# A change to a kernel

A Trainium2 kernel in raw Bass. Each change is traced through the code before it is run; then its result is given, and at the end why.

## The inputs

From the reference program:

~~~python
kernel_name = 'mk_vit_tower_d1_tok_img256_r4_9300f0'
~~~

The reference program's inputs, by name, type and shape:

~~~text
x: float32 [4, 1, 1024, 64]
L0_tok_d_gamma_batched: float32 [1024, 1024]
L0_tok_Wq: float32 [64, 64]
L0_tok_bq: float32 [64]
L0_tok_Wk: float32 [64, 64]
L0_tok_bk: float32 [64]
L0_tok_Wv: float32 [64, 64]
L0_tok_bv: float32 [64]
L0_tok_Wo: float32 [64, 64]
L0_tok_bo: float32 [64]
L0_tok_prelu_a: float32 []
L0_attn_Wx: float32 [64, 128]
L0_attn_bx: float32 [128]
L0_attn_Wbc: float32 [64, 256]
L0_attn_bbc: float32 [256]
L0_attn_Wd: float32 [64, 128]
L0_attn_bd: float32 [128]
L0_attn_Wy: float32 [128, 64]
L0_attn_by: float32 [64]
L0_ffn_gate_w: float32 [64, 16]
L0_ffn_gate_b: float32 [16]
L0_ffn_w1: float32 [16, 64, 128]
L0_ffn_w2: float32 [16, 64, 128]
L0_ffn_w3: float32 [16, 128, 64]
~~~

## The kernel

This version passes the check below. Parts that the changes do not touch are left out, as marked.

~~~python
from contextlib import ExitStack
import concourse.bass as bass
from concourse import mybir
F32 = mybir.dt.float32
F32R = mybir.dt.float32r
BF16 = mybir.dt.bfloat16
I32 = mybir.dt.int32
ALU = mybir.AluOpType
ACT = mybir.ActivationFunctionType
AX_X = mybir.AxisListType.X
PE_ENGINE = mybir.EngineType.PE
P = 128
NB, T, D = 4, 1024, 64
CH = 128
NE, HID = 16, 128
HALVES, UNITS = 2, 4
BH = NB // HALVES
CW = T // 2
JT = T // P
UT = BH * CW // P
HT = 2 * UT
STEPS = JT
BLOCKS = BH * T * 2 // P + NE
GB = 4
GROUPS = BLOCKS // GB
EPS = 1e-5
# ... lines 27 to 36 stand in the diff
        def sem(name):
            return ctx.enter_context(nc.semaphore(name))
        slots_dram = [nc.dram_tensor(f"slots{h}", [BLOCKS * P, 2 * D], F32).ap() for h in range(HALVES)]
        results_dram = [nc.dram_tensor(f"results{h}", [BLOCKS * P, D], F32).ap() for h in range(HALVES)]
        x_raw = sb("x_raw", [P, NB * T])
# ... lines 42 to 45 left out
        mixed = sb("mixed", [P, 2, BH, CW])
        ret = sb("ret", [P, CW])
        h = sb("h", [P, HALVES, HT, D])
        centered = sb("centered", [P, 2, UT, D])
        squares = sb("squares", [P, 2, UT, D])
# ... lines 51 to 53 left out
        ssm_rows = sb("ssm_rows", [P, UT, 2 * D])
        ffn_rows = sb("ffn_rows", [P, HALVES, HT, 2 * D])
        ssm_in = sb("ssm_in", [P, BH, CW], F32R)
        gate_in = sb("gate_in", [P, BH, CW], F32R)
        keep = sb("keep", [P, 2, CW])
        take = sb("take", [P, 2, CW])
        xb = sb("xb", [P, 2, CW])
        cb = sb("cb", [P, 2, CW])
        drive = take
        state = sb("state", [P, BH, 2, CW])
        read = cb
# ... lines 65 to 75 stand in the diff
        ones = sb("ones", [P, P], BF16)
        rank_of = sb("rank_of", [P, NE])
        not_first = sb("not_first", [P, NE, HT])
        ones16 = sb("ones16", [P, NE])
        block_no = sb("block_no", [1, BLOCKS])
        iota_i = sb("iota_i", [P, BLOCKS], I32)
        zeros = sb("zeros", [P, 256])
# ... lines 83 to 92 stand in the diff
        n_blocks = sb("n_blocks", [P, NE])
        blocks_to = sb("blocks_to", [P, NE])
        first_slot = sb("first_slot", [P, NE])
# ... lines 96 to 102 stand in the diff
        expd = sb("expd", [P, HALVES, HT])
        den = sb("den", [P, HALVES, HT])
        weight = sb("weight", [P, HALVES, HT, 2])
# ... lines 106 to 113 left out
        res = over_dg(4 * wide, narrow, D)
        w3_sb = place[:, 4 * wide + narrow:4 * wide + narrow + NE * D]
# ... lines 116 to 128 stand in the diff
        consts_pool = sem("consts_pool")
        consts = sem("consts")
        w_split_hi, w_split = sem("w_split_hi"), sem("w_split")
# ... lines 132 to 137 stand in the diff
        var_done = [sem("var1"), sem("var2")]
        std_done = [sem("std1"), sem("std2")]
        norm_done = [sem("norm1"), sem("norm2")]
        high_done = [sem("high1"), sem("high2")]
        rows_done = [sem("rows1"), sem("rows2")]
        turned = [sem("turned1"), sem("turned2")]
        in_done = [sem("in1"), sem("in2")]
        db_done, xc_done, sig_done, b_read = sem("db_done"), sem("xc_done"), sem("sig_done"), sem("b_read")
        xb_done, cb_done = sem("xb_done"), sem("cb_done")
        u_done, scan_done, read_done = sem("u_done"), sem("scan_done"), sem("read_done")
        wy_done, h2_done = sem("wy_done"), sem("h2_done")
        gate_done, logits_done = sem("gate_done"), sem("logits_done")
        chosen_done, count_done, count_read = sem("chosen_done"), sem("count_done"), sem("count_read")
        slot_done, owner_done, diff_done, exp_done = sem("slot_done"), sem("owner_done"), sem("diff_done"), sem("exp_done")
        w12_hi_done, w12_lo_done = sem("w12_hi_done"), sem("w12_lo_done")
# ... lines 153 to 155 left out
        hid_done, silu_done, act_done = sem("hid_done"), sem("silu_done"), sem("act_done")
        aturned, ain_done = sem("aturned"), sem("ain_done")
        res_done, res_read = sem("res_done"), sem("res_read")
        stored = [sem("stored0"), sem("stored1")]
        gathered = [sem(f"gathered{i}") for i in range(HALVES * COMBINES)]
        combined = sem("combined")
        out_done = sem("out_done")
        dve_step = sem("dve_step")
# ... lines 164 to 183 stand in the diff
                    sp.dma_start(dg[:, th, 2 * jj:2 * jj + 2, :],
# ... lines 185 to 191 stand in the diff
            sp.wait_ge(consts, 1)
            for hh in range(HALVES):
                flat = slots_dram[hh].rearrange("(p a z c) e -> p a z (c e)", p=P, a=ZEROINGS, c=2)
# ... lines 195 to 202 stand in the diff
                n = hh * GROUPS + g
                if g == 0:
                    sp.wait_ge(scattered[hh], 16 * 2 * HT)
                if n >= 2:
                    sp.wait_ge(sturned, n - 1)
# ... lines 208 to 233 left out
        def _(pool):
            n = [0]
            def link(ins):
                n[0] += 1
                ins.then_inc(consts_pool, 1)
                pool.wait_ge(consts_pool, n[0])
# ... lines 240 to 252 left out
            link(pool.iota(iota_i[:, :], [[1, BLOCKS]], 0, 0))
            pool.tensor_copy(block_no[:, :], iota_i[0:1, :]).then_inc(consts, 1)
            pool.wait_ge(scores_done, UNITS * STEPS)
# ... lines 256 to 262 stand in the diff
                pool.wait_ge(slot_done, hh + 1)
                for i in range(HT):
# ... lines 265 to 268 left out
            def gather(hh):
                n0 = hh * GROUPS
                for s in range(2):
# ... lines 272 to 277 stand in the diff
                            pool.indirect_dma_start(
                                out=back_v[:, hh, i, k, :], out_offset=None, in_=results_dram[hh],
                                in_offset=bass.IndirectOffsetOnAxis(ap=slot_i[:, hh, i, k:k + 1], axis=0)
# ... lines 281 to 286 left out
        def _(s):
            def projections(hh):
                for use in range(2, 10):
                    b, kind, th = (use - 2) // 4, (use - 2) % 4 // 2, use % 2
                    s.wait_ge(proj_done, 10 * hh + use + 1)
                    dst = qk[:, hh, 1 if kind == 0 else 0, b * T + th * CW:b * T + (th + 1) * CW]
                    s.activation(dst, ring[:, use % 4, :], ACT.Identity,
                                 bias=vec[:, (BK if kind == 0 else BQ):(BK if kind == 0 else BQ) + 1]).then_inc(proj_high, 1)
            def norm_squares(which, u):
                s.wait_ge(center[which], u + 1)
                if u >= 1:
                    s.wait_ge(var_done[which], u)
                s.activation(squares[:, which], centered[:, which], ACT.Square).then_inc(squared[which], 1)
            def norm_std(which, u):
                s.wait_ge(var_done[which], u + 1)
                s.activation(stats[:, which, 3, :], stats[:, which, 2, :], ACT.Sqrt, scale=1.0 / D,
                             bias=eps[:, 0:1]).then_inc(std_done[which], 1)
            def rows_of(which, u):
                hh, c = unit_of(u)
                return ssm_rows[:, :, :] if which == 0 else ffn_rows[:, hh, c * UT:(c + 1) * UT, :]
            def norm_high(which, u):
# ... lines 308 to 313 stand in the diff
                for b in range(BH):
                    s.wait_ge(turned[which], 2 * u + b + 1)
                    if u >= 1:
                        if which == 0:
                            s.wait_ge(xc_done, 2 * u)
                        else:
                            s.wait_ge(gate_done, u)
                    s.activation(dst[:, b, :], (bank6, bank7)[b][:, :], ACT.Copy).then_inc(in_done[which], 1)
            def sigmoids(u, b):
                w = 2 * u + b
                s.wait_ge(db_done, w + 1)
                if w >= 2:
# ... lines 326 to 331 stand in the diff
                if w >= 2:
                    s.wait_ge(u_done, w - 1)
                    s.wait_ge(wy_done, u)
# ... lines 335 to 341 stand in the diff
                    if b == BH:
                        s.wait_ge(proj_done, 10)
                    c = b % BH * T
                    s.activation(x_parts[:, c:c + T], x_raw[:, b * T:(b + 1) * T], ACT.Copy).then_inc(x_high, 1)
            x_highs(0)
# ... lines 347 to 393 stand in the diff
                    s.wait_ge(hid_done, n - 1)
                s.activation(slots_t[:, n % 2].rearrange("p n c -> p (n c)"), ring[:, 0, :], ACT.Copy).then_inc(sin_done, 1)
# ... lines 396 to 415 left out
        def _(pe):
            def split_product(dst, moving, lo_col, n, last=True):
# ... lines 418 to 424 stand in the diff
                    if use >= 4:
                        pe.wait_ge(proj_free, 10 * hh + use - 3)
                    if use < 2:
                        b = use
                        pe.wait_ge(x_split, hh * BH + b + 1)
                        for j in range(JT):
                            x0 = b * T + j * P
                            for part, w in enumerate((w_hi, w_lo)):
                                mm = pe.matmul(ring[:, use, j * D:(j + 1) * D], x_parts[:, x0:x0 + P],
# ... lines 434 to 439 left out
            def scores(u, j):
                m = u * STEPS + j
                hh, th = unit_of(u)
                if j == 0:
                    pe.wait_ge(proj_free, 10 * hh + 10)
                if m >= 2:
                    pe.wait_ge(mixed_done, m - 1)
                for b in range(BH):
                    for part in range(2):
                        mm = pe.matmul(ring[:, 2 * (m % 2) + b, :], qk[:, hh, 1 + part, b * T + j * P:b * T + (j + 1) * P],
                                       qk[:, hh, 0, b * T + th * CW:b * T + (th + 1) * CW],
                                       start=part == 0, stop=part == 1)
                mm.then_inc(scores_done, 1)
            def pv(u, j):
                m = u * STEPS + j
                hh, th = unit_of(u)
                pe.wait_ge(mixed_done, m + 1)
                if j == 0 and u >= 1:
                    pe.wait_ge(ret_done, u)
                for b in range(BH):
# ... lines 460 to 487 stand in the diff
                    mm.then_inc(turned[which], 1)
            def delta_and_b(u, b):
                w = 2 * u + b
                pe.wait_ge(in_done[0], 2 * u + 2)
# ... lines 492 to 513 stand in the diff
                    mm = pe.matmul(bank5[:, i * D:(i + 1) * D], read[:, b, t * P:(t + 1) * P], wy_sb[:, :],
# ... lines 515 to 566 stand in the diff
                pe.wait_ge(ld_slots[n % 2], 16 * (n // 2 + 1))
                if n >= 1:
                    pe.wait_ge(sin_done, n)
                for k in range(GB):
                    mm = pe.transpose(ring[:, 0, k * P:(k + 1) * P], slots[:, n % 2, k, :], ident[:, :])
                mm.then_inc(sturned, 1)
# ... lines 573 to 619 left out
        def _(dve):
            steps = [0]
            def link(ins):
                steps[0] += 1
                ins.then_inc(dve_step, 1)
                dve.wait_ge(dve_step, steps[0])
            def row_of(c0, n, shape):
                return row[:, c0:c0 + n].unsqueeze(1).broadcast_to(shape)
            def x_lows(hh):
                for b in range(hh * BH, (hh + 1) * BH):
                    dve.wait_ge(x_high, b + 1)
                    c = slice(b % BH * T, (b % BH + 1) * T)
                    dve.tensor_tensor(x_parts[D:P, c], x_raw[D:P, b * T:(b + 1) * T], x_parts[D:P, c],
                                      ALU.subtract).then_inc(x_split, 1)
# ... lines 634 to 648 left out
            def mix_step(u, j):
                m = u * STEPS + j
                hh, th = unit_of(u)
                if u < 2 and j % 2 == 0:
                    dve.wait_ge(load_of_dg(th, j), 16)
                dve.wait_ge(scores_done, m + 1)
                if m >= 2:
                    dve.wait_ge(pv_done, m - 1)
                dve.tensor_tensor(mixed[:, m % 2], ring[:, 2 * (m % 2):2 * (m % 2) + 2, :],
                                  dg[:, th, j, :].unsqueeze(1).broadcast_to([P, BH, CW]), ALU.mult).then_inc(mixed_done, 1)
            def unit_h(u):
                hh, c = unit_of(u)
                return h[:, hh, c * UT:(c + 1) * UT, :]
# ... lines 662 to 672 stand in the diff
                hu = unit_h(u)
                link(dve.tensor_reduce(stats[:, which, 0, :], hu, AX_X, ALU.add))
                link(dve.tensor_scalar(stats[:, which, 1, :], stats[:, which, 0, :], -1.0 / D, None, ALU.mult))
                dve.tensor_tensor(centered[:, which], hu, stats[:, which, 1, :].unsqueeze(2).broadcast_to([P, UT, D]),
                                  ALU.add).then_inc(center[which], 1)
# ... lines 678 to 680 left out
            def norm_scale(which, u):
# ... lines 682 to 685 left out
                dve.tensor_tensor(normed[:, which], centered[:, which],
                                  stats[:, which, 4, :].unsqueeze(2).broadcast_to([P, UT, D]), ALU.mult).then_inc(norm_done[which], 1)
            def norm_low(which, u):
                hh, c = unit_of(u)
# ... lines 690 to 703 stand in the diff
                dve.wait_ge(u_done, w + 1)
                start = 0.0 if c == 0 else state[:, b, 0, CW - 1:CW]
                dve.tensor_tensor_scan(state[:, b, c, :], keep[:, w % 2, :], drive[:, w % 2, :], start,
                                       ALU.mult, ALU.add).then_inc(scan_done, 1)
                dve.wait_ge(scan_done, w + 1)
                dve.wait_ge(cb_done, w + 1)
                dve.tensor_tensor(read[:, b, :], state[:, b, c, :], cb[:, w % 2, :], ALU.mult).then_inc(read_done, 1)
            def residual(u):
                hu = unit_h(u)
                dve.wait_ge(wy_done, u + 1)
                dve.tensor_tensor(hu, bank5[:, :].rearrange("p (i d) -> p i d", d=D), hu, ALU.add).then_inc(h2_done, 1)
                dve.wait_ge(h2_done, u + 1)
                link(dve.tensor_tensor(hu, hu, row_of(RY, D, [P, UT, D]), ALU.add))
# ... lines 717 to 725 stand in the diff
                dve.wait_ge(logits_done, 2 * hh + 2)
                for k in range(2):
                    link(dve.tensor_reduce(best[:, hh, k, :], lg, AX_X, ALU.max))
# ... lines 729 to 732 left out
                    if k == 0:
                        link(dve.scalar_tensor_tensor(out=lg, in0=top[:, 0], scalar=-3e38, in1=lg,
                                                      op0=ALU.mult, op1=ALU.add))
                dve.tensor_tensor(chosen[:, :, :], top[:, 0], top[:, 1], ALU.add).then_inc(chosen_done, 1)
                dve.tensor_tensor(diff[:, hh, :], best[:, hh, 1, :], best[:, hh, 0, :], ALU.subtract).then_inc(diff_done, 1)
                dve.wait_ge(count_done, hh + 1)
                in_tile = bank5[:, HT * NE:2 * HT * NE].rearrange("p (i e) -> p e i", e=NE)
                link(dve.tensor_copy(counts[:, :, :], in_tile))
                link(dve.tensor_tensor_scan(counts_to[:, :, :].rearrange("p e i -> p (e i)"),
# ... lines 742 to 758 left out
            def owners(hh):
                link(dve.tensor_tensor(owner[:, :, :], blocks_to[0:1, :].unsqueeze(1).broadcast_to([1, BLOCKS, NE]),
                                       block_no[:, :].unsqueeze(2).broadcast_to([1, BLOCKS, NE]), ALU.is_le))
                link(dve.tensor_reduce(owner_f[:, :], owner[:, :, :], AX_X, ALU.add))
                link(dve.tensor_scalar(owner_f[:, :], owner_f[:, :], float(NE - 1), None, ALU.min))
                dve.tensor_copy(owner_i[:, hh, :], owner_f[:, :]).then_inc(owner_done, 1)
            def weights(hh):
                dve.wait_ge(exp_done, hh + 1)
                link(dve.tensor_scalar(den[:, hh, :], expd[:, hh, :], 1.0, None, ALU.add))
# ... lines 768 to 818 stand in the diff
                dve.wait_ge(silu_done, n + 1)
# ... lines 820 to 822 left out
                dve.tensor_tensor(act[:, n % 2], h2, silu[:, n % 2], ALU.mult).then_inc(act_done, 1)
# ... lines 824 to 842 left out
def kernel(**inputs):
# ... lines 844 to 846 left out
    def a(name):
        return np.asarray(inputs[name])
    def both(m):
        return np.concatenate([m, m], axis=0)
# ... lines 851 to 867 stand in the diff
    nc = bacc.Bacc("TRN2", target_bir_lowering=False, num_devices=1)
# ... lines 869 to 873 left out
~~~

## The check

Each version is built for the chip and then run in the instruction-level simulator with its race detector on. The run must end, and the outputs must be finite and agree with the reference within bounds. A version can fail by a data race, a semaphore race, a deadlock, NaN or inf, wrong values, a read of memory that it has not written, or a refusal by the build. The simulator fills memory that was never written with NaN and refuses most reads of bytes that still belong to an earlier tile.

## Change 1, to the kernel above

~~~diff
--- before.py
+++ after.py
@@ -27,10 +27,21 @@
 ZEROINGS = 4
 LAST_TILES = 4
 COMBINES = HT // LAST_TILES
-Q0, K0, V0, X0, B0, C0, D0, G0, WCOLS = 0, 128, 256, 320, 448, 576, 704, 832, 848
+Q0, K0, X0, B0, C0, D0, G0, V0, WCOLS = 0, 128, 256, 384, 512, 640, 768, 784, 848
 BQ, BK, BX, BB, BC, BD, PRELU, NVEC = 0, 1, 2, 3, 4, 5, 6, 7
-RV, RO, RY, RG, NROW = 0, 64, 128, 192, 208
-def build_layer(nc, xT, dgT, wproj, vecs, rows, wo, wy, w12, w3, out):
+RO, RY, RG, RV, NROW = 0, 64, 128, 144, 208
+VW, VB, VO, VCOLS = 0, 128, 256, 320
+K_NORM1 = 2
+K_TURN1 = 6
+K_SSM = 7
+K_OUT = 12
+K_NORM2 = 13
+K_TURN2 = 19
+K_GATE = 20
+K_ROUTE = 21
+SLOTS = UNITS * STEPS + K_ROUTE + 2
+W12_SLOTS = [33, 34, 36, 38]
+def build_layer(nc, xT, dgT, wproj, vecs, rows, wvo, wy, w12, w3, out):
     with ExitStack() as ctx:
         def sb(name, shape, dt=F32):
             return ctx.enter_context(nc.sbuf_tensor(name, shape, dt))
@@ -65,11 +76,11 @@
         w_raw = mixed[:, :, :, :].rearrange("p a b n -> p (a b n)")[:, 0:WCOLS]
         w_hi = sb("w_hi", [P, WCOLS], F32R)
         w_lo = sb("w_lo", [P, WCOLS], F32R)
+        gate_w = sb("gate_w", [P, 2 * NE], F32R)
         vec = sb("vec", [P, NVEC])
         neg_bd = sb("neg_bd", [P, 1])
         eps = sb("eps", [P, 1])
         row = sb("row", [P, NROW])
-        wo_sb = sb("wo_sb", [P, D])
         wy_sb = sb("wy_sb", [P, D])
         ident = sb("ident", [P, P])
         before = sb("before", [P, P], BF16)
@@ -83,10 +94,9 @@
         logits = sb("logits", [P, HT, NE])
         best = sb("best", [P, HALVES, 2, HT])
         top = sb("top", [P, 2, HT, NE])
-        spare = [buf[:, 1].rearrange("p i d -> p (i d)") for buf in (centered, squares)]
-        r_a, slot = (spare[1][:, k * HT * NE:(k + 1) * HT * NE].rearrange("p (i e) -> p i e", e=NE) for k in range(2))
-        counts, counts_to = (spare[0][:, k * HT * NE:(k + 1) * HT * NE].rearrange("p (e i) -> p e i", i=HT)
-                             for k in range(2))
+        r_a, slot = (x_raw[:, k * HT * NE:(k + 1) * HT * NE].rearrange("p (i e) -> p i e", e=NE) for k in range(2))
+        counts, counts_to = (x_raw[:, k * HT * NE:(k + 1) * HT * NE].rearrange("p (e i) -> p e i", i=HT)
+                             for k in range(2, 4))
         r_b = sb("r_b", [P, HT])
         chosen = sb("chosen", [P, HT, NE], BF16)
         n_int = sb("n_int", [P, NE], I32)
@@ -96,7 +106,7 @@
         offset = counts_to
         slot_f = sb("slot_f", [P, HT, 2])
         slot_i = sb("slot_i", [P, HALVES, HT, 2], I32)
-        owner = centered[0:1].rearrange("p a i d -> p (a i d)")[:, 0:BLOCKS * NE].rearrange("p (n e) -> p n e", e=NE)
+        owner = x_raw[0:1, 4 * HT * NE:4 * HT * NE + BLOCKS * NE].rearrange("p (n e) -> p n e", e=NE)
         owner_f = sb("owner_f", [1, BLOCKS])
         owner_i = sb("owner_i", [1, HALVES, BLOCKS], I32)
         diff = sb("diff", [P, HALVES, HT])
@@ -116,13 +126,17 @@
         slots_t = qk[:, 0, 2, 0:wide].rearrange("p (s n c) -> p s n c", s=2, c=P)
         w12_hi = qk[:, 0, 0:2, :].rearrange("p a n -> p (a n)")
         w12_lo = qk[:, 1, 0:2, :].rearrange("p a n -> p (a n)")
+        w12_stage = x_raw[:, BH * T:NB * T].rearrange("p (s n) -> p s n", s=2)
         back_v = x_raw[:, :].rearrange("p (h i k d) -> p h i k d", h=HALVES, k=2, d=D)
+        wvo_sb = mixed[0:D, 1, 1, 0:VCOLS]
+        bb = ssm_rows[:, :, :].rearrange("p i c -> p (i c)").rearrange("p (s n) -> p s n", s=2)
         ring = ctx.enter_context(nc.psum_tensor("ring", [P, 4, CW], F32))
         acc = ctx.enter_context(nc.psum_tensor("acc", [P, CW], F32))
         bank5 = ctx.enter_context(nc.psum_tensor("bank5", [P, CW], F32))
         bank6 = ctx.enter_context(nc.psum_tensor("bank6", [P, CW], F32))
         bank7 = ctx.enter_context(nc.psum_tensor("bank7", [P, CW], F32))
-        ld_w, ld_vec, ld_wo, ld_wy, ld_w3, ld_w12 = (sem(f"ld_{n}") for n in ("w", "vec", "wo", "wy", "w3", "w12"))
+        ld_w, ld_vec, ld_wo, ld_wy, ld_w3 = (sem(f"ld_{n}") for n in ("w", "vec", "wo", "wy", "w3"))
+        ld_w12 = [sem(f"ld_w12_{i}") for i in range(4)]
         ld_x = [sem(f"ld_x{i}") for i in range(NB)]
         ld_dg = [sem(f"ld_dg{i}") for i in range(8)]
         zeroed = sem("zeroed")
@@ -132,6 +146,8 @@
         x_high, x_split = sem("x_high"), sem("x_split")
         proj_done, proj_high, proj_free = sem("proj_done"), sem("proj_high"), sem("proj_free")
         scores_done, mixed_done, pv_done, ret_done = sem("scores_done"), sem("mixed_done"), sem("pv_done"), sem("ret_done")
+        gate_w_done = sem("gate_w_done")
+        vo_done, bb_done, b_done = sem("vo_done"), sem("bb_done"), sem("b_done")
         y_done, y_read = sem("y_done"), sem("y_read")
         center = [sem("center1"), sem("center2")]
         squared = [sem("squared1"), sem("squared2")]
@@ -164,20 +180,18 @@
         block = ctx.enter_context(nc.Block())
         def unit_of(u):
             return u // 2, u % 2
-        def cycle(g):
-            return (g if g < UNITS else None, g - 1 if 0 <= g - 1 < UNITS else None,
-                    g - 2 if 0 <= g - 2 < UNITS else None)
         def load_of_dg(th, j):
             return ld_dg[4 * th + j // 2]
         @block.sync
         def _(sp):
-            sp.dma_start(w_raw[:, :], wproj).then_inc(ld_w, 16)
-            sp.dma_start(vec[:, :], vecs).then_inc(ld_vec, 16)
-            sp.dma_start(row[:, :], rows).then_inc(ld_vec, 16)
+            sp.dma_start(w_raw[:, 0:V0], wproj).then_inc(ld_w, 16)
+            sp.dma_start(wvo_sb, wvo).then_inc(ld_wo, 16)
             def load_x(b):
                 for r in (0, D):
                     sp.dma_start(x_raw[r:r + D, b * T:(b + 1) * T], xT[b]).then_inc(ld_x[b], 16)
             load_x(0)
+            sp.dma_start(vec[:, :], vecs).then_inc(ld_vec, 16)
+            sp.dma_start(row[:, 0:RV], rows).then_inc(ld_vec, 16)
             load_x(1)
             for th in range(2):
                 for jj in range(4):
@@ -185,7 +199,6 @@
                                  dgT[2 * jj * P:(2 * jj + 2) * P, th * CW:(th + 1) * CW]
                                  .rearrange("(a p) t -> p a t", p=P)).then_inc(ld_dg[4 * th + jj], 16)
                 if th == 0:
-                    sp.dma_start(wo_sb[:, :], wo).then_inc(ld_wo, 16)
                     sp.dma_start(wy_sb[:, :], wy).then_inc(ld_wy, 16)
                     load_x(2)
                     load_x(3)
@@ -195,8 +208,11 @@
                 for i in range(ZEROINGS):
                     sp.dma_start(flat[:, i], zeros[:, :].unsqueeze(1).broadcast_to([P, flat.shape[2], 256])).then_inc(zeroed, 16)
             sp.wait_ge(x_split, NB)
-            for r in (0, D):
-                sp.dma_start(x_raw[r:r + D, :], w12).then_inc(ld_w12, 16)
+            for i in range(4):
+                if i >= 2:
+                    sp.wait_ge(w12_lo_done, i - 1)
+                for r in (0, D):
+                    sp.dma_start(w12_stage[r:r + D, i % 2, :], w12[:, i * 1024:(i + 1) * 1024]).then_inc(ld_w12[i], 16)
             sp.wait_ge(mixed_done, UNITS * STEPS)
             sp.dma_start(w3_sb[:, :], w3).then_inc(ld_w3, 16)
             def load_slots(hh, g):
@@ -256,7 +272,7 @@
             for i in range(4):
                 c = slice(i * 1024, (i + 1) * 1024)
                 pool.wait_ge(w12_hi_done, i + 1)
-                pool.tensor_tensor(w12_lo[:, c], x_raw[:, c], w12_hi[:, c], ALU.subtract).then_inc(w12_lo_done, 1)
+                pool.tensor_tensor(w12_lo[:, c], w12_stage[:, i % 2, :], w12_hi[:, c], ALU.subtract).then_inc(w12_lo_done, 1)
             def scatter(hh):
                 pool.wait_ge(zeroed, 16 * HALVES * ZEROINGS)
                 pool.wait_ge(rows_done[1], 2 * hh + 2)
@@ -272,6 +288,7 @@
                     pool.wait_ge(stored[s], 16 * ((n0 + GROUPS) // 2))
                 if hh == 0:
                     pool.wait_ge(w12_lo_done, 4)
+                    pool.wait_ge(owner_done, HALVES)
                 for m in range(COMBINES):
                     for i in range(m * LAST_TILES, (m + 1) * LAST_TILES):
                         for k in range(2):
@@ -308,6 +325,7 @@
                 s.wait_ge(norm_done[which], u + 1)
                 if which == 0 and u >= 1:
                     s.wait_ge(turned[0], 2 * u)
+                    s.wait_ge(b_read, 2 * u)
                 s.activation(rows_of(which, u)[:, :, 0:D].bitcast(F32R), normed[:, which], ACT.Copy).then_inc(high_done[which], 1)
             def take_turned(which, u):
                 dst = ssm_in if which == 0 else gate_in
@@ -326,6 +344,9 @@
                     s.wait_ge(scan_done, w - 1)
                 s.activation(take[:, w % 2, :], bank6[:, :], ACT.Sigmoid, bias=vec[:, BD:BD + 1]).then_inc(sig_done, 1)
                 s.activation(keep[:, w % 2, :], bank6[:, :], ACT.Sigmoid, scale=-1.0, bias=neg_bd[:, 0:1]).then_inc(sig_done, 1)
+                s.wait_ge(b_done, w + 1)
+                s.wait_ge(turned[0], 2 * u + 2)
+                s.activation(bb[:, b, :], bank7[:, :], ACT.Identity, bias=vec[:, BB:BB + 1]).then_inc(bb_done, 1)
             def x_and_c(u, b):
                 w = 2 * u + b
                 s.wait_ge(xc_done, w + 1)
@@ -335,7 +356,12 @@
                 s.activation(xb[:, w % 2, :], bank7[:, :], ACT.Identity, bias=vec[:, BX:BX + 1]).then_inc(xb_done, 1)
                 s.activation(cb[:, w % 2, :], bank6[:, :], ACT.Identity, bias=vec[:, BC:BC + 1]).then_inc(cb_done, 1)
             s.wait_ge(ld_w, 16)
-            s.activation(w_hi[:, :], w_raw[:, :], ACT.Copy).then_inc(w_split_hi, 1)
+            s.activation(w_hi[:, 0:V0], w_raw[:, 0:V0], ACT.Copy).then_inc(w_split_hi, 1)
+            s.wait_ge(w_split, 1)
+            s.activation(gate_w[:, 0:NE], w_hi[:, G0:G0 + NE].bitcast(F32), ACT.Copy)
+            s.activation(gate_w[:, NE:2 * NE], w_lo[:, G0:G0 + NE].bitcast(F32), ACT.Copy).then_inc(gate_w_done, 1)
+            s.wait_ge(vo_done, 1)
+            s.activation(w_hi[:, V0:V0 + D], acc[:, 0:D], ACT.Copy).then_inc(w_split_hi, 1)
             def x_highs(hh):
                 for b in range(hh * BH, (hh + 1) * BH):
                     s.wait_ge(ld_x[b], 32)
@@ -347,47 +373,51 @@
             s.wait_ge(ld_vec, 32)
             projections(0)
             s.wait_ge(consts, 1)
-            for g in range(UNITS + 2):
-                mix, first, second = cycle(g)
-                if g == 1:
+            def take_y(u):
+                s.wait_ge(pv_done, (u + 1) * STEPS)
+                if u >= 1:
+                    s.wait_ge(y_done, u)
+                s.activation(ret[:, :], acc[:, :], ACT.Copy).then_inc(ret_done, 1)
+            def w12_high(i):
+                s.wait_ge(ld_w12[i], 32)
+                s.wait_ge(scores_done, 2 * STEPS)
+                c = slice(i * 1024, (i + 1) * 1024)
+                s.activation(w12_hi[:, c], w12_stage[:, i % 2, :], ACT.Copy).then_inc(w12_hi_done, 1)
+            for m in range(SLOTS):
+                if m == 2 * STEPS:
+                    projections(1)
+                for u in range(UNITS):
+                    k = m - (u + 1) * STEPS
+                    if k == K_NORM2 + 1:
+                        norm_squares(1, u)
+                    if k == K_NORM2 + 2:
+                        norm_std(1, u)
+                    if k == K_NORM2 + 3:
+                        norm_high(1, u)
+                    if k == K_TURN2:
+                        take_turned(1, u)
+                    if k == 0:
+                        take_y(u)
+                    if k == K_NORM1:
+                        norm_squares(0, u)
+                    if k == K_NORM1 + 1:
+                        norm_std(0, u)
+                    if k == K_NORM1 + 2:
+                        norm_high(0, u)
+                    if k == K_TURN1:
+                        take_turned(0, u)
+                    if k in (K_SSM, K_SSM + 2):
+                        sigmoids(u, (k - K_SSM) // 2)
+                    if k in (K_SSM + 1, K_SSM + 3):
+                        x_and_c(u, (k - K_SSM) // 2)
+                    if k == K_ROUTE + 1 and u % 2 == 1:
+                        hh = u // 2
+                        s.wait_ge(diff_done, hh + 1)
+                        s.activation(expd[:, hh, :], diff[:, hh, :], ACT.Exp).then_inc(exp_done, 1)
+                if m == STEPS:
                     x_highs(1)
-                if g == 2:
-                    projections(1)
-                if second is not None:
-                    norm_squares(1, second)
-                if first is not None:
-                    norm_squares(0, first)
-                if second is not None:
-                    norm_std(1, second)
-                if first is not None:
-                    norm_std(0, first)
-                if second is not None:
-                    norm_high(1, second)
-                if first is not None:
-                    norm_high(0, first)
-                if second is not None:
-                    take_turned(1, second)
-                if first is not None:
-                    take_turned(0, first)
-                    sigmoids(first, 0)
-                    x_and_c(first, 0)
-                    sigmoids(first, 1)
-                    x_and_c(first, 1)
-                if g == 2:
-                    s.wait_ge(ld_w12, 32)
-                    s.wait_ge(scores_done, 2 * STEPS)
-                    for i in range(4):
-                        c = slice(i * 1024, (i + 1) * 1024)
-                        s.activation(w12_hi[:, c], x_raw[:, c], ACT.Copy).then_inc(w12_hi_done, 1)
-                if second is not None and second % 2 == 1:
-                    hh = second // 2
-                    s.wait_ge(diff_done, hh + 1)
-                    s.activation(expd[:, hh, :], diff[:, hh, :], ACT.Exp).then_inc(exp_done, 1)
-                if mix is not None:
-                    s.wait_ge(pv_done, (mix + 1) * STEPS)
-                    if mix >= 1:
-                        s.wait_ge(y_done, mix)
-                    s.activation(ret[:, :], acc[:, :], ACT.Copy).then_inc(ret_done, 1)
+                if m in W12_SLOTS:
+                    w12_high(W12_SLOTS.index(m))
             def take_slots(n):
                 s.wait_ge(sturned, n + 1)
                 if n >= 2:
@@ -418,7 +448,7 @@
                 pe.matmul(dst, w_hi[:, lo_col:lo_col + n], moving, start=True, stop=False)
                 return pe.matmul(dst, w_lo[:, lo_col:lo_col + n], moving, start=False, stop=True)
             def projections(hh):
-                pe.wait_ge(w_split, 1)
+                pe.wait_ge(w_split, 2)
                 if hh:
                     pe.wait_ge(mixed_done, 2 * STEPS)
                 for use in range(10):
@@ -460,28 +490,25 @@
                     mm = pe.matmul(acc[b * D:(b + 1) * D, :], v[:, hh, b, j, :], mixed[:, m % 2, b, :],
                                    start=j == 0, stop=j == JT - 1)
                 mm.then_inc(pv_done, 1)
-            def y_product(u):
+            def turn_y(u):
                 pe.wait_ge(ret_done, u + 1)
-                if u == 0:
-                    pe.wait_ge(ld_wo, 16)
-                else:
-                    pe.wait_ge(h2_done, u)
-                    pe.wait_ge(xb_done, 2 * u)
-                for i in range(UT):
-                    b, t = i % BH, i // BH
-                    mm = pe.matmul((bank5, bank7)[b][:, t * D:(t + 1) * D], ret[b * D:(b + 1) * D, t * P:(t + 1) * P],
-                                   wo_sb[b * D:(b + 1) * D, :], start=True, stop=True)
+                pe.wait_ge(y_read, u)
+                if u >= 2:
+                    pe.wait_ge(h2_done, u - 1)
+                for t in range(UT // BH):
+                    mm = pe.transpose(bank5[:, t * P:(t + 1) * P], ret[:, t * P:(t + 1) * P], ident[:, :])
                 mm.then_inc(y_done, 1)
             def turn_rows(which, u):
                 hh, c = unit_of(u)
                 rows_ = ssm_rows[:, :, :] if which == 0 else ffn_rows[:, hh, c * UT:(c + 1) * UT, :]
                 pe.wait_ge(rows_done[which], u + 1)
-                if which == 0 and u >= 1:
-                    pe.wait_ge(in_done[1], 2 * u)
-                pe.wait_ge(y_read, 2 * min(u + 1 + which, UNITS))
-                if which == 1:
-                    pe.wait_ge(xb_done, 2 * u + 2)
-                    pe.wait_ge(cb_done, 2 * u + 2)
+                latest = u if which == 0 else min(u + 2, UNITS)
+                pe.wait_ge(xb_done, 2 * latest)
+                pe.wait_ge(cb_done, 2 * latest)
+                before_ = u - 1 if which == 0 else u
+                if before_ >= 1:
+                    pe.wait_ge(in_done[1], 2 * before_)
+                    pe.wait_ge(logits_done, before_)
                 for b in range(BH):
                     for t in range(UT // BH):
                         mm = pe.transpose((bank6, bank7)[b][:, t * P:(t + 1) * P], rows_[:, t * BH + b, :], ident[:, :])
@@ -492,22 +519,22 @@
                 if b == 1:
                     pe.wait_ge(cb_done, w)
                     pe.wait_ge(xb_done, w)
-                split_product(bank6[:, :], ssm_in[:, b, :], D0, CH)
-                split_product(bank7[:, :], ssm_in[:, b, :], B0, CH).then_inc(db_done, 1)
+                split_product(bank6[:, :], ssm_in[:, b, :], D0, CH).then_inc(db_done, 1)
+                split_product(bank7[:, :], ssm_in[:, b, :], B0, CH).then_inc(b_done, 1)
             def x_and_c(u, b):
                 w = 2 * u + b
-                pe.wait_ge(b_read, w + 1)
-                split_product(bank7[:, :], ssm_in[:, b, :], X0, CH)
                 pe.wait_ge(sig_done, 2 * w + 2)
-                split_product(bank6[:, :], ssm_in[:, b, :], C0, CH).then_inc(xc_done, 1)
+                split_product(bank6[:, :], ssm_in[:, b, :], C0, CH)
+                pe.wait_ge(bb_done, w + 1)
+                split_product(bank7[:, :], ssm_in[:, b, :], X0, CH).then_inc(xc_done, 1)
             def ssm_out(u):
                 if u == 0:
                     pe.wait_ge(ld_wy, 16)
-                    pe.wait_ge(y_read, 2)
-                else:
-                    pe.wait_ge(logits_done, u)
-                    if u % 2 == 0:
-                        pe.wait_ge(count_read, u // 2)
+                pe.wait_ge(y_read, min(u + 2, UNITS))
+                if u >= 1:
+                    pe.wait_ge(h2_done, u)
+                if u == UNITS - 1:
+                    pe.wait_ge(count_read, 1)
                 pe.wait_ge(read_done, 2 * u + 2)
                 for i in range(UT):
                     b, t = i % BH, i // BH
@@ -515,52 +542,51 @@
                                    start=True, stop=True)
                 mm.then_inc(wy_done, 1)
             def gate(u):
+                pe.wait_ge(gate_w_done, 1)
                 pe.wait_ge(in_done[1], 2 * u + 2)
-                pe.wait_ge(y_read, 2 * min(u + 2, UNITS))
-                pe.wait_ge(h2_done, u + 1)
                 for i in range(UT):
                     b, t = i % BH, i // BH
-                    for part, w in enumerate((w_hi, w_lo)):
-                        mm = pe.matmul(bank5[:, i * NE:(i + 1) * NE], gate_in[:, b, t * P:(t + 1) * P],
-                                       w[:, G0:G0 + NE], start=part == 0, stop=part == 1)
+                    mm = pe.matmul(bank6[:, i * 2 * NE:(i + 1) * 2 * NE], gate_in[:, b, t * P:(t + 1) * P],
+                                   gate_w[:, :], start=True, stop=True)
                 mm.then_inc(gate_done, 1)
             def count(hh):
                 pe.wait_ge(chosen_done, hh + 1)
+                pe.wait_ge(h2_done, 3 + hh)
                 picked = chosen[:, :, :].rearrange("p i e -> p (i e)")
                 pe.matmul(bank5[:, 0:HT * NE], before[:, :], picked, start=True, stop=True)
                 pe.matmul(bank5[:, HT * NE:2 * HT * NE], ones[:, :], picked, start=True, stop=True).then_inc(count_done, 1)
+            pe.wait_ge(ld_wo, 16)
+            pe.matmul(acc[:, 0:D], wvo_sb[:, VW:VW + P], wvo_sb[:, VO:VO + D], start=True, stop=True)
+            pe.matmul(acc[:, D:2 * D], wvo_sb[:, VB:VB + P], wvo_sb[:, VO:VO + D], start=True, stop=True).then_inc(vo_done, 1)
             projections(0)
             pe.wait_ge(consts, 1)
-            for g in range(UNITS + 2):
-                mix, first, second = cycle(g)
-                if g == 2:
+            for m in range(SLOTS):
+                if m == 2 * STEPS:
                     projections(1)
-                for j in range(STEPS):
-                    if mix is not None:
-                        scores(mix, j)
-                        if j >= 1:
-                            pv(mix, j - 1)
-                    if j == 0 and second is not None:
-                        ssm_out(second)
-                    if j == 0 and first is not None:
-                        y_product(first)
-                    if j == 4 and second is not None:
-                        turn_rows(1, second)
-                    if j == 4 and first is not None:
-                        turn_rows(0, first)
-                    if j == 5 and second is not None:
-                        gate(second)
-                    if j == 5 and first is not None:
-                        delta_and_b(first, 0)
-                    if j == 6 and second is not None and second % 2 == 1:
-                        count(second // 2)
-                    if j == 6 and first is not None:
-                        x_and_c(first, 0)
-                        delta_and_b(first, 1)
-                    if j == 7 and first is not None:
-                        x_and_c(first, 1)
-                if mix is not None:
-                    pv(mix, JT - 1)
+                if m < UNITS * STEPS:
+                    scores(m // STEPS, m % STEPS)
+                    if m % STEPS >= 1:
+                        pv(m // STEPS, m % STEPS - 1)
+                for u in range(UNITS):
+                    k = m - (u + 1) * STEPS
+                    if k == K_GATE:
+                        gate(u)
+                    if k == K_TURN2:
+                        turn_rows(1, u)
+                    if k == K_OUT:
+                        ssm_out(u)
+                    if k in (K_SSM, K_SSM + 2):
+                        delta_and_b(u, (k - K_SSM) // 2)
+                    if k in (K_SSM + 1, K_SSM + 3):
+                        x_and_c(u, (k - K_SSM) // 2)
+                    if k == K_TURN1:
+                        turn_rows(0, u)
+                    if k == 0:
+                        turn_y(u)
+                    if k == K_ROUTE and u % 2 == 1:
+                        count(u // 2)
+                if m < UNITS * STEPS and m % STEPS == STEPS - 1:
+                    pv(m // STEPS, STEPS - 1)
             experts = {}
             def turn_slots(hh, g):
                 n = hh * GROUPS + g
@@ -662,11 +688,9 @@
             def prelu(u):
                 dve.wait_ge(y_done, u + 1)
                 hu = unit_h(u)
-                for b in range(BH):
-                    dve.tensor_tensor(hu.rearrange("p (t b) d -> p t b d", b=BH)[:, :, b, :],
-                                      (bank5, bank7)[b][:, 0:UT // BH * D].rearrange("p (t d) -> p t d", d=D),
-                                      row_of(RO, D, [P, UT // BH, D]), ALU.add).then_inc(y_read, 1)
-                dve.wait_ge(y_read, 2 * u + 2)
+                dve.tensor_tensor(hu, bank5[:, :].rearrange("p (i d) -> p i d", d=D), row_of(RO, D, [P, UT, D]),
+                                  ALU.add).then_inc(y_read, 1)
+                dve.wait_ge(y_read, u + 1)
                 link(dve.tensor_scalar(prelu_neg, hu, 0.0, vec[:, PRELU:PRELU + 1], ALU.min, ALU.mult))
                 link(dve.scalar_tensor_tensor(out=hu, in0=hu, scalar=0.0, in1=prelu_neg, op0=ALU.max, op1=ALU.add))
             def norm_center(which, u):
@@ -690,14 +714,12 @@
                 rows_ = ssm_rows[:, :, :] if which == 0 else ffn_rows[:, hh, c * UT:(c + 1) * UT, :]
                 dve.wait_ge(high_done[which], u + 1)
                 dve.tensor_tensor(rows_[:, :, D:2 * D], normed[:, which], rows_[:, :, 0:D], ALU.subtract).then_inc(rows_done[which], 1)
-            def ssm_b(u, b):
-                w = 2 * u + b
-                dve.wait_ge(sig_done, 2 * w + 2)
-                dve.scalar_tensor_tensor(out=drive[:, w % 2, :], in0=bank7[:, :], scalar=vec[:, BB:BB + 1],
-                                         in1=take[:, w % 2, :], op0=ALU.add, op1=ALU.mult).then_inc(b_read, 1)
-            def ssm_scan(u, b):
+            def ssm(u, b):
                 w = 2 * u + b
                 _, c = unit_of(u)
+                dve.wait_ge(sig_done, 2 * w + 2)
+                dve.wait_ge(bb_done, w + 1)
+                dve.tensor_tensor(drive[:, w % 2, :], bb[:, b, :], take[:, w % 2, :], ALU.mult).then_inc(b_read, 1)
                 dve.wait_ge(xb_done, w + 1)
                 dve.wait_ge(b_read, w + 1)
                 dve.tensor_tensor(drive[:, w % 2, :], drive[:, w % 2, :], xb[:, w % 2, :], ALU.mult).then_inc(u_done, 1)
@@ -717,9 +739,10 @@
             def take_logits(u):
                 hh, c = unit_of(u)
                 dve.wait_ge(gate_done, u + 1)
-                dve.tensor_tensor(logits[:, c * UT:(c + 1) * UT, :],
-                                  bank5[:, 0:UT * NE].rearrange("p (i e) -> p i e", e=NE),
-                                  row_of(RG, NE, [P, UT, NE]), ALU.add).then_inc(logits_done, 1)
+                parts = bank6[:, 0:2 * UT * NE].rearrange("p (i a e) -> p i a e", a=2, e=NE)
+                lg = logits[:, c * UT:(c + 1) * UT, :]
+                link(dve.tensor_tensor(lg, parts[:, :, 0, :], row_of(RG, NE, [P, UT, NE]), ALU.add))
+                dve.tensor_tensor(lg, parts[:, :, 1, :], lg, ALU.add).then_inc(logits_done, 1)
             def route(hh):
                 full = [P, HT, NE]
                 lg = logits[:, :, :]
@@ -768,51 +791,43 @@
                 link(dve.reciprocal(weight[:, hh, :, 0], den[:, hh, :]))
                 link(dve.tensor_tensor(weight[:, hh, :, 1], expd[:, hh, :], weight[:, hh, :, 0], ALU.mult))
             dve.wait_ge(w_split_hi, 1)
-            dve.tensor_tensor(w_lo[:, :], w_raw[:, :], w_hi[:, :], ALU.subtract).then_inc(w_split, 1)
+            dve.tensor_tensor(w_lo[:, 0:V0], w_raw[:, 0:V0], w_hi[:, 0:V0], ALU.subtract).then_inc(w_split, 1)
+            dve.wait_ge(w_split_hi, 2)
+            dve.tensor_tensor(w_lo[:, V0:V0 + D], acc[:, 0:D], w_hi[:, V0:V0 + D], ALU.subtract).then_inc(w_split, 1)
+            link(dve.tensor_copy(row[:, RV:RV + D], acc[:, D:2 * D]))
             x_lows(0)
             dve.wait_ge(ld_vec, 32)
             link(dve.tensor_scalar(neg_bd[:, :], vec[:, BD:BD + 1], -1.0, None, ALU.mult))
             projections(0)
             dve.wait_ge(consts, 1)
-            for g in range(UNITS + 2):
-                mix, first, second = cycle(g)
-                if g == 2:
+            for m in range(SLOTS):
+                if m == 2 * STEPS:
                     projections(1)
-                for j in range(STEPS):
-                    if mix is not None:
-                        mix_step(mix, j)
-                    if g == 1 and j == 0:
-                        x_lows(1)
-                    if j == 0 and second is not None:
-                        residual(second)
-                    if j == 0 and first is not None:
-                        prelu(first)
-                    for u, which in ((second, 1), (first, 0)):
-                        if u is None:
-                            continue
-                        if j == 1:
+                if m < UNITS * STEPS:
+                    mix_step(m // STEPS, m % STEPS)
+                for u in range(UNITS):
+                    k = m - (u + 1) * STEPS
+                    for which, k0 in ((1, K_NORM2), (0, K_NORM1 - 1)):
+                        if k == k0:
+                            (residual if which else prelu)(u)
+                        if k == k0 + 1:
                             norm_center(which, u)
-                        if j == 2:
+                        if k == k0 + 2:
                             norm_var(which, u)
-                        if j == 3:
+                        if k == k0 + 3:
                             norm_scale(which, u)
-                    if j == 3:
-                        for u, which in ((second, 1), (first, 0)):
-                            if u is not None:
-                                norm_low(which, u)
-                    if j == 5 and second is not None:
-                        take_logits(second)
-                    if j == 5 and first is not None:
-                        ssm_b(first, 0)
-                    if j == 6 and second is not None and second % 2 == 1:
-                        route(second // 2)
-                    if j == 6 and first is not None:
-                        ssm_scan(first, 0)
-                        ssm_b(first, 1)
-                    if j == 7 and first is not None:
-                        ssm_scan(first, 1)
-                    if j == 7 and second is not None and second % 2 == 1:
-                        owners(second // 2)
+                        if k == k0 + 4:
+                            norm_low(which, u)
+                    if k in (K_SSM + 2, K_SSM + 4):
+                        ssm(u, (k - K_SSM) // 2 - 1)
+                    if k == K_GATE:
+                        take_logits(u)
+                    if k == K_ROUTE and u % 2 == 1:
+                        route(u // 2)
+                    if k == K_ROUTE + 1 and u % 2 == 1:
+                        owners(u // 2)
+                if m == STEPS:
+                    x_lows(1)
             weights(0)
             weights(1)
             def gated(n):
@@ -851,17 +866,19 @@
     wq, wk, wbc = a("L0_tok_Wq"), a("L0_tok_Wk"), a("L0_attn_Wbc")
     n = wbc.shape[1] // 2
     bbc = a("L0_attn_bbc")
-    wproj = both(np.concatenate([wq, wq, wk, wk, a("L0_tok_Wv"), a("L0_attn_Wx"), wbc[:, :n], wbc[:, n:],
+    wproj = both(np.concatenate([wq, wq, wk, wk, a("L0_attn_Wx"), wbc[:, :n], wbc[:, n:],
                                  a("L0_attn_Wd"), a("L0_ffn_gate_w")], axis=1))
     vecs = np.stack([both(a("L0_tok_bq")), both(a("L0_tok_bk")), a("L0_attn_bx"), bbc[:n], bbc[n:], a("L0_attn_bd"),
                      np.broadcast_to(a("L0_tok_prelu_a"), (P,))], axis=1)
-    rows = np.broadcast_to(np.concatenate([a("L0_tok_bv"), a("L0_tok_bo"), a("L0_attn_by"), a("L0_ffn_gate_b")]), (P, NROW))
+    rows = np.broadcast_to(np.concatenate([a("L0_tok_bo"), a("L0_attn_by"), a("L0_ffn_gate_b")]), (P, RV))
+    wv_t = a("L0_tok_Wv").T
+    wvo = np.concatenate([wv_t, wv_t, np.broadcast_to(a("L0_tok_bv")[:, None], (D, P)), a("L0_tok_Wo")], axis=1)
     w12 = np.concatenate([a("L0_ffn_w1"), a("L0_ffn_w2")], axis=2).transpose(1, 0, 2).reshape(D, -1)
     arrays = {
         "xT": a("x").reshape(NB, T, D).transpose(0, 2, 1),
         "dgT": a("L0_tok_d_gamma_batched").T,
         "wproj": wproj, "vecs": vecs, "rows": rows,
-        "wo": both(a("L0_tok_Wo")), "wy": a("L0_attn_Wy"), "w12": w12,
+        "wvo": wvo, "wy": a("L0_attn_Wy"), "w12": w12,
         "w3": a("L0_ffn_w3").transpose(1, 0, 2).reshape(HID, -1),
     }
     arrays = {k: np.ascontiguousarray(m) for k, m in arrays.items()}
~~~

### Trace

1. Hunk inventory, in order.
   - Column maps: X0..V0 move, V0=784 comes last; RV=144; slot constants K_*, SLOTS=55.
   - `gate_w` added, `wo_sb` dropped.
   - `r_a`, `slot`, `counts`, `counts_to` and `owner` move into `x_raw`.
   - `w12_stage`, `wvo_sb` (in `mixed`) and `bb` (over `ssm_rows`) added; `ld_w12` becomes four semaphores; `gate_w_done`, `vo_done`, `bb_done`, `b_done` are new.
   - SP load order; W12 staging; Pool low parts and a new gather wait.
   - ACT, PE and DVE are rescheduled by slot; y becomes a transpose into bank5; gate moves to bank6; `ssm_b` and `ssm_scan` merge into `ssm`.
   - Host arrays: `wproj`, `rows`, `wvo`.

2. Columns. `wproj` = 128+128+128 (X)+128+128+128 (D)+16 = 784 = V0, and the offsets agree. `rows` = 64+64+16 = 144 = RV. The DMA fills `row[:, 0:RV]`; DVE fills 144..207 from `acc[:, D:2*D]`, linked before projections. The bytes are disjoint.

3. Does folding Wo into V keep the values? `wvo[:,0:128]` is [WvT, WvT], so the first matmul gives Wv·Wo on both 64-row halves; the second gives bv·Wo on every partition. Mixing is linear and Wo followed it directly, with `RO` added afterwards. The values hold.

4. Start-up. PE waits `ld_wo`, writes bank `acc`, increments `vo_done`. ACT waits `w_split` 1, writes `gate_w`, waits `vo_done`, copies `acc[:, 0:D]`, and raises `w_split_hi` to 2. DVE waits for 2 before its `acc` reads. PE waits `w_split` 2. The bias copy is still outstanding then, but PE next writes `acc` in pv(0,0), behind `mixed_done` 1, which DVE issues after that linked copy. Both groups use `start=True` without accumulation, so cleared bits cost nothing.
   `wvo_sb` occupies flat 1536..1855 of `mixed`, the loaded part of `w_raw` 0..783; mix step 1 overwrites `wvo_sb` only after DVE passed `w_split_hi` 2, hence after `vo_done`. Closed. There is no cycle: DVE's first subtraction needs only `w_split_hi` 1.

5. `x_raw`. UT=8, HT=16, HT*NE=256. Four arrays cover 0..1023, `owner` 1024..1791, `w12_stage` 2048..4095. DVE reaches route(0) in slot 37, long after `x_high` and `x_lows` of the first half. SP overwrites the upper half only after `x_split` 4, which covers both readers. Stage reuse: i=2 waits `w12_lo_done` 1, i=3 waits 2; Pool's low part follows `w12_hi_done`, so ACT's read is covered.
   Does `back_v` overwrite scratch? Gather 0 writes 0..2047 after `owner_done` 2; owners(1) is the last user. Gather 1 follows on Pool, after `w12_lo_done` 4. Closed.

6. W12 deadlock? Pool waits `scores_done` 32 (PE slot 31), then `w12_hi_done` 1 (ACT slot 33). SP's i=2 load then proceeds, and ACT asks for it in slot 36. ACT's parts 0 and 1 depend only on `x_split`. No loop.

7. bank5. Slots: turn_y 8, 16, 24, 32; ssm_out 20, 28, 36, 44; count 37, 53.
   turn_y(2) waits `y_read` 2 and `h2_done` 1: readers of slots 16 and 20. ssm_out(2) waits `y_read` 4 and `h2_done` 2. count(0) waits `h2_done` 3. ssm_out(3) waits `h2_done` 3 and `count_read` 1. count(1) waits `h2_done` 4. Every writer has its prior reader. The transpose leaves columns t*128+b*64+d, so i=t*2+b, matching `h`.

8. bank6 and bank7. Relative to unit u: turn 6, products 7 to 10, then turn2(u-1) at 11, gate(u-1) at 12, next turn at 14.
   turn_rows(0,u) waits `xb_done` and `cb_done` 2u, `in_done[1]` 2(u-1), `logits_done` u-1; the last gate issued is u-2, so u-1 is the right count. turn_rows(1,u) waits 2·min(u+2,4), covering unit u+1's products; at u=3 that is 8. gate(u) waits `in_done[1]` 2u+2 before overwriting bank6.
   Inside the products, C into bank6 waits `sig_done` 2w+2 and X into bank7 waits `bb_done` w+1; delta(u,1) waits `cb_done` and `xb_done` w=2u+1. Since the Trainium skill's PSUM page says a collision is judged per bank and quadrant, these bank-level waits suffice.

9. `bb` over `ssm_rows`, the riskiest alias. ACT writes it after `turned[0]` 2u+2, when both sets of transposes have read the rows. The next unit's ACT write waits `b_read` 2u; DVE's norm_low follows through `high_done`. For u=1: `b_read` 2 comes from ssm(0,1) in slot 19, and norm_high(0,1) stands in slot 20. Data and order agree.

10. Scan buffers. ssm(u,b) waits `sig_done`, `bb_done`, `xb_done`, `cb_done`. ACT reuses `take` behind `scan_done` w-1 and `cb` behind `wy_done` u; for u=1 the latter comes from slot 20, before ACT's slot 24. The state start is unchanged.

11. Gate arithmetic. Stationary `gate_in`, moving `gate_w` 32 columns: 8·32=256 columns. `take_logits` reads part 0 and then part 1, one PSUM input each, with a linked add between. `gate_w`'s first copy has no increment; the second does, behind it on ACT, whose queue is strict FIFO by the Trainium skill's PSUM page. The later `in_done[1]` is also ACT's. Closed.

12. Cross-engine cycle? First trip: at slot 8 ACT take_y(0) waits `pv_done` 8, from the end of PE slot 7; turn_y(0) waits `ret_done` 1; pv(1,0) follows in slot 9. Middle: slot 16 puts projections(1) first on all three engines; PE needs `mixed_done` 16, from DVE slot 15, and x_split 4 from slot 8. ACT's slot 15 sigmoids(0,0) need `db_done` and `b_done` 1 from PE slot 15, already issued. Normalisation 2 runs 13 to 17, turn 19, gate 20, route 21, each consumer in the same or a later slot. Last: owners(1) and exp in slot 54, within SLOTS=55. In slot 53 DVE raises `chosen_done` before it waits `count_done`. Dependencies never run backwards.

13. Left out: the storage of `prelu_neg` and the bodies of norm_var and the expert code. The verdict rests on the printed lines, in which every buffer move has its wait. The riskiest access is `bb` over `ssm_rows`, closed by `s.wait_ge(b_read, 2 * u)` together with `turned[0]`. The forecast is a pass, with the unseen aliases as the remaining doubt.

Verdict before the run: it passes the check (chance of passing: 83 in 100).

### Result

The version deadlocked.

~~~text
DeadlockException: Deadlock detected!
simulate(): machine quiescent with 22 timeline(s) still parked — deadlock:
  core 0 I-1727: parked on SemWait { wait: SyncWait { sync_type: semaphore, id: 169, ant_name: Some("h2_done"), wait_mode: sem_ge_imm, wait_value: Some(3), wait_reg: None }, receive_overhead_ns: 29 }
  core 0 I-253: parked on SemWait { wait: SyncWait { sync_type: semaphore, id: 179, ant_name: Some("w12_hi_done"), wait_mode: sem_ge_imm, wait_value: Some(4), wait_reg: None }, receive_overhead_ns: 35 }
  core 0 I-5018: parked on SemWait { wait: SyncWait { sync_type: semaphore, id: 173, ant_name: Some("count_done"), wait_mode: sem_ge_imm, wait_value: Some(1), wait_reg: None }, receive_overhead_ns: 7 }
[cut]
~~~

## Trying a fix

I-1727 waits for `h2_done` 3; I-5018 waits for `count_done` 1. Only `count(0)` on PE fits the first, since `ssm_out(3)` stands behind it. `count(0)` and `route(0)` fall in slot 37: u=1, k=21. `residual(2)` falls there too: u=2, k=13, and it raises `h2_done` to 3. DVE walks u upwards, so `route(0)` waits for `count_done` before `residual(2)` is issued, while `count(0)` waits for that residual. With `route(0)` issued before `residual(2)` on DVE, the added `pe.wait_ge(h2_done, 3 + hh)` cannot simply be dropped, because `count(0)` overwrites all of bank5, which `residual(2)` reads. Pool's `w12_hi_done` 4 wait is a consequence: ACT reaches part 3 only at the end of slot 38. A repair must issue the residual before the route on DVE. Route 1 stands in slot 53, after `residual(3)` in slot 45, and has no such inversion.

~~~diff
--- before.py
+++ after.py
@@ -823,4 +823,6 @@
                     if k == K_GATE:
                         take_logits(u)
+                for u in range(UNITS):
+                    k = m - (u + 1) * STEPS
                     if k == K_ROUTE and u % 2 == 1:
                         route(u // 2)
~~~

In slot 37 DVE now issues `residual(2)`, whose `wy_done` 3 comes from PE slot 36, and `norm_low(0, 3)` before `route(0)`. Then `count(0)` has `h2_done` 3 and `chosen_done` 1, and `count_done` follows. `owners` stays one slot after its route. Later waits point to earlier slots. The moved work uses no printed buffer of the route. The remaining risk is a fault after slot 37 that the deadlock hid, in the left-out expert code or the `x_raw` aliases. Chance of passing: 85 in 100.

The patched version passed the check.

The run confirms that issuing `residual(2)` before `route(0)` cures the deadlock; the patched version was not run on a chip. Every wait and the reschedule stay. `chosen_done` now follows `residual(2)` and `norm_low(0, 3)`. Moving `owners` was not tested alone. "Later waits point to earlier slots" is false: some suppliers share the slot. "No printed buffer of the route" is false: both use bank5, ordered by `h2_done` and `count_done`. "A repair must issue the residual before the route" is too strict: with `count`'s wait kept, `residual(2)` need only be issued before DVE's wait for `count_done`, not before the whole of `route(0)`.

## Why change 1 failed

The deciding rule, from the code, is that an engine's increment standing behind its own wait cannot satisfy the supplier of that wait. Before the change, `count` had no `h2_done` wait, and `residual(second)` ran at `j == 0`, ahead of `route` at `j == 6`. A chip should hang too (not run): the Trainium skill's page on debugging hangs names unsatisfiable waits as a cause.

The trace in hindsight. Step 12 went wrong. It states "each consumer in the same or a later slot" and "Dependencies never run backwards", but a shared slot says nothing about order inside it. It ran `count_done` only for the last trip, slot 53, where no cycle exists. The first routing trip, slot 37, was not run, although step 5 had placed `route(0)` there.

Step 7 accepted "count(0) waits `h2_done` 3" as a cover against a race and did not ask where its supplier, `residual(2)`, stands on DVE. In the failed version's order the cover itself is needed, and the patched version keeps it. Step 13's forecast fell with step 12.

Step 6 was too narrow in saying that ACT's parts 0 and 1 "depend only on `x_split`": `w12_high` also waits `scores_done` 16, which PE supplies in slot 15, so this did no harm.

To carry over. When a reschedule interleaves several units in one slot loop and adds a wait, find the instruction that supplies each waited value and its place within the slot on its own engine. Do this for every trip where two units' constants meet, not only the last.
